# A change to a kernel

A Trainium2 kernel in raw Bass. Each change is traced through the code before it is run; then its result is given, and at the end why.

## The inputs

From the reference program:

~~~python
kernel_name = 'mk_decoder_preln_d4_seqx_r8_cc23e3'
~~~

The reference program's inputs, by name, type and shape:

~~~text
x: float32 [16, 100, 128]
ctx_768: float32 [16, 1444, 96]
mask_BxS_bf1: bool [16, 100]
mask_BxS2_bf1: bool [16, 1444]
L0_attn_ln_g: float32 [128]
L0_attn_ln_b: float32 [128]
L0_attn_w_qkv: float32 [384, 128]
L0_attn_b_qkv: float32 [384]
L0_attn_w_ent: float32 [1, 128]
L0_attn_b_ent: float32 [1]
L0_attn_w_out: float32 [128, 128]
L0_attn_b_out: float32 [128]
L0_xattn_Wq: float32 [128, 1024]
L0_xattn_Wk: float32 [96, 1024]
L0_xattn_Wv: float32 [96, 1024]
L0_xattn_Wo: float32 [1024, 128]
L0_xattn_bo: float32 [128]
L0_ffn_gate_w: float32 [128, 8]
L0_ffn_gate_b: float32 [8]
L0_ffn_w1: float32 [8, 128, 512]
L0_ffn_w3: float32 [8, 128, 512]
L0_ffn_w2: float32 [8, 512, 128]
L1_attn_w_attn: float32 [384, 128]
L1_attn_w_proj: float32 [128, 128]
L1_xattn_Wq: float32 [128, 128]
L1_xattn_bq: float32 [128]
L1_xattn_Wk: float32 [128, 96]
L1_xattn_bk: float32 [128]
L1_xattn_Wv: float32 [128, 96]
L1_xattn_bv: float32 [128]
L1_ffn_gate_w: float32 [16, 128]
L1_ffn_expert_bias: float32 [16]
L1_ffn_w1: float32 [16, 64, 128]
L1_ffn_b1: float32 [16, 64]
L1_ffn_w2: float32 [16, 128, 64]
L1_ffn_b2: float32 [16, 128]
L1_ffn_w3: float32 [16, 64, 128]
L1_ffn_b3: float32 [16, 64]
L1_ffn_sw1: float32 [128, 128]
L1_ffn_sb1: float32 [128]
L1_ffn_sw2: float32 [128, 128]
L1_ffn_sb2: float32 [128]
L1_ffn_sw3: float32 [128, 128]
L1_ffn_sb3: float32 [128]
L2_attn_q1_w: float32 [128, 128]
L2_attn_q2_w: float32 [128, 128]
L2_attn_k1_w: float32 [128, 128]
L2_attn_k2_w: float32 [128, 128]
L2_attn_v_w: float32 [256, 128]
L2_attn_c_w: float32 [128, 256]
L2_attn_subln_w: float32 [16]
L2_attn_lq1: float32 [8]
L2_attn_lk1: float32 [8]
L2_attn_lq2: float32 [8]
L2_attn_lk2: float32 [8]
L2_attn_bn_gamma: float32 [128]
L2_attn_bn_beta: float32 [128]
L2_xattn_wq: float32 [128, 128]
L2_xattn_bq: float32 [128]
L2_xattn_wk: float32 [96, 128]
L2_xattn_bk: float32 [128]
L2_xattn_wv: float32 [96, 128]
L2_xattn_bv: float32 [128]
L2_xattn_wo: float32 [128, 128]
L2_xattn_bo: float32 [128]
L2_ffn_router_w: float32 [8, 128]
L2_ffn_router_b: float32 [8]
L2_ffn_w1: float32 [8, 128, 512]
L2_ffn_b1: float32 [8, 512]
L2_ffn_w2: float32 [8, 512, 128]
L2_ffn_b2: float32 [8, 128]
L2_ffn_gamma: float32 [128]
L2_ffn_beta: float32 [128]
L3_attn_Wq: float32 [128, 128]
L3_attn_bq: float32 [128]
L3_attn_Wk: float32 [128, 128]
L3_attn_bk: float32 [128]
L3_attn_Wv: float32 [128, 128]
L3_attn_bv: float32 [128]
L3_attn_Wo: float32 [128, 128]
L3_attn_bo: float32 [128]
L3_xattn_Wq: float32 [128, 128]
L3_xattn_Wk: float32 [96, 128]
L3_xattn_Wv: float32 [96, 128]
L3_xattn_W_film_in: float32 [128, 256]
L3_xattn_b_film_in: float32 [256]
L3_xattn_W_film_out: float32 [128, 256]
L3_xattn_b_film_out: float32 [256]
L3_xattn_g_norm_in: float32 [128]
L3_xattn_b_norm_in: float32 [128]
L3_xattn_g_norm_out: float32 [128]
L3_xattn_b_norm_out: float32 [128]
L3_xattn_g_ffn: float32 [128]
L3_xattn_b_ffn: float32 [128]
L3_xattn_W1: float32 [128, 512]
L3_xattn_b1: float32 [512]
L3_xattn_W2: float32 [512, 128]
L3_xattn_b2: float32 [128]
L3_xattn_log_dt: float32 [128]
L3_xattn_A_re: float32 [128, 64]
L3_xattn_A_im: float32 [128, 64]
L3_xattn_C_re: float32 [128, 64]
L3_xattn_C_im: float32 [128, 64]
L3_xattn_D_skip: float32 [128]
L3_xattn_mod_gate: float32 []
L3_ffn_wg: float32 [8, 128]
L3_ffn_bg: float32 [8]
L3_ffn_Wgate: float32 [8, 512, 128]
L3_ffn_Wup: float32 [8, 512, 128]
L3_ffn_Wdown: float32 [8, 128, 512]
~~~

## The kernel

This version passes the check below. Parts that the changes do not touch are left out, as marked.

~~~python
import math
from contextlib import ExitStack
import numpy as np
import concourse.bass as bass
from concourse import mybir
F32 = mybir.dt.float32
BF16 = mybir.dt.bfloat16
F32R = mybir.dt.float32r
U8 = mybir.dt.uint8
ACT = mybir.ActivationFunctionType
ALU = mybir.AluOpType
AX = mybir.AxisListType
B, S, D = 16, 100, 128
# ... lines 14 to 16 left out
GT = GB * S
# ... lines 18 to 27 left out
class Semaphores:
    def __init__(self, made):
# ... lines 30 to 38 left out
        self.dve_done = made("dve_done")
# ... lines 40 to 69 left out
        self.probs_ready = made("probs_ready")
# ... lines 71 to 295 left out
def build(nc, dram, where, out):
# ... lines 297 to 320 left out
    ps = ctx.enter_context(nc.psum_tensor("ps", [128, 8, 512], F32))
# ... lines 322 to 327 left out
    ident_bf = sb("ident_bf", [128, 128], BF16)
    causal_bf = sb("causal_bf", [S, GT], BF16)
# ... lines 330 to 468 left out
    def bank(n, cols=GT, rows=128, at=0):
        return ps[0:rows, n, at:at + cols]
# ... lines 471 to 896 left out
    def _(act):
# ... lines 898 to 907 left out
        def self_attention(n):
# ... lines 909 to 976 left out
            def unit(u, par, first=False, last=False):
                for k in range(8):
                    act.wait_ge(s.shifted, 1)
                    act.sem_inc(s.shifted, -1)
                    nc.scalar.activation(probs[:, k % 2, :].rearrange("p (c t) -> p c t", c=2),
                                         ps[0:S, 2 * (k % 2):2 * (k % 2) + 2, 0:GT], ACT.Exp,
                                         scale=float(cfg["scale"])).then_inc(s.probs_ready, 1)
# ... lines 984 to 1276 left out
    def _(dve):
# ... lines 1278 to 2207 left out
        nc.vector.tensor_copy(ident_bf[:, :], W("const", "ident")).then_inc(s.dve_done, 1)
# ... lines 2209 to 2214 left out
        nc.vector.tensor_copy(causal_bf[:, :], W("const", "causal")).then_inc(s.dve_done, 1)
        dve.wait_ge(s.dve_done, 1)
        dve.sem_inc(s.dve_done, -1)
        dve.sem_inc(s.start_act, 1)
        dve.sem_inc(s.w_cross_free, 1)
        dve.sem_inc(ctx_free[0], 1)
        dve.sem_inc(ctx_free[1], 1)
        dve.sem_inc(s.stage_pe, 1)
        stages(layernorm, self_attention, cross_heads, cross_single, cross_narrow, feed_forward, film_block)
        dve.sem_inc(s.x_final, 1)
    @block.tensor
    def _(pe):
        mm = nc.tensor.matmul
        ident = W("const", "ident")
        def layernorm(src, eps=0, affine=None, add=False):
            pe.wait_ge(s.stage_pe, 1)
            pe.sem_inc(s.stage_pe, -1)
            for g in range(NG):
                mm(bank(g), W("const", "mean"), group(src, g), start=True, stop=True).then_inc(s.mean, 1)
            for g in range(NG):
                pe.wait_ge(s.squared, 1)
                pe.sem_inc(s.squared, -1)
                for j in range(GB):
                    ins = mm(bank(4 + g, 1, S, j), squares[:, GB * g + j, :], W("const", "mean")[:, 0:1], start=True, stop=True)
                ins.then_inc(s.variance, 1)
            for g in range(NG):
                pe.wait_ge(s.inverse_ready, 1)
                pe.sem_inc(s.inverse_ready, -1)
                mm(bank(g), W("const", "ones")[0:S, :], group(deviation, g)[0:S], start=True, stop=True).then_inc(s.inverse_spread, 1)
        def self_attention(n):
            cfg = SELF[SA[n]]
            nsm, vw, wst = cfg["nsm"], cfg["vw"], SA[n]
            pe.wait_ge(s.stage_pe, 1)
            pe.sem_inc(s.stage_pe, -1)
            if cfg.get("quant"):
                pe.wait_ge(s.magnitudes, 1)
                pe.sem_inc(s.magnitudes, -1)
                mm(ps[:, 0, 0:3], W("const", "ones"), col[:, 0:3], start=True, stop=True).then_inc(s.totals, 1)
            pe.wait_ge(s.stage_pe, 1)
            pe.sem_inc(s.stage_pe, -1)
            wqk, wv, wo = W(wst, "wqk"), W(wst, "wv"), W(wst, "wo")
            per = 4 // nsm
            for m in range(2 * nsm):
                for g in range(NG):
                    if m > 1:
                        pe.wait_ge(s.heads_read, 1)
                        pe.sem_inc(s.heads_read, -1)
                    mm(bank(4 * (m % 2) + g), wqk[:, m * 128:m * 128 + 128], group(xn, g), start=True, stop=True).then_inc(s.proj_full, 1)
                if cfg.get("unit"):
                    for g in range(NG):
                        pe.wait_ge(s.head_sq, 1)
                        pe.sem_inc(s.head_sq, -1)
                        mm(bank(4 * (m % 2) + g), W("const", "head_rows"), group(squares, g), start=True, stop=True).then_inc(s.head_norm, 1)
            pe.wait_ge(s.heads_read, 8)
            pe.sem_inc(s.heads_read, -8)
            if cfg.get("gate"):
                for b in range(B):
                    mm(bank(5, 1, S, b), W("const", "ones")[0:1, 0:S], W(wst, "bv")[:, 128:129], start=True, stop=False)
                    ins = mm(bank(5, 1, S, b), xn[:, b, :], wv[:, 128:129], start=False, stop=True)
                ins.then_inc(s.gate_logits, 1)
            def value_rows(u, i):
                pe.wait_ge(s.proj_free, 1)
                pe.sem_inc(s.proj_free, -1)
                if cfg["bias"]:
                    mm(bank(6, 16 * vw, S), W("const", "ones")[0:1, 0:S], W(wst, "bv")[:, 0:16 * vw], start=True, stop=False)
                mm(bank(6, 16 * vw, S), xn[:, per * u + i, :], wv[:, 0:16 * vw], start=not cfg["bias"],
                   stop=True).then_inc(s.proj_full, 1)
            def scores(k, par):
                slot, half = k // 2, k % 2
                i, sm = slot // nsm, slot % nsm
                q = q_rows[par][:, :].rearrange("p (m g t) -> p m g t", m=nsm, g=4)
                keys = k_diag[par][:, :].rearrange("p (m g j t) -> p m g j t", m=nsm, g=4, j=4)
                if k == 0:
                    for m in range(nsm):
                        pe.wait_ge(stack_loaded[m][par], 240)
                        pe.sem_inc(stack_loaded[m][par], -240)
                for c in range(2):
                    g, at = 2 * half + c, slice(S * i, S * i + S)
                    if cfg["causal"]:
                        mm(bank(2 * (k % 2) + c, GT, S), ident_bf[0:S, 0:S], causal_bf[:, :], start=True, stop=False)
                    last = mm(bank(2 * (k % 2) + c, GT, S), q[:, sm, g, at], keys[:, sm, g, :, at], start=not cfg["causal"], stop=True)
                last.then_inc(s.scores, 1)
            def turn(k, first):
                pe.wait_ge(s.probs_ready, 1)
                pe.sem_inc(s.probs_ready, -1)
                if not first:
                    pe.wait_ge(s.probsT_ready, 2)
                    pe.sem_inc(s.probsT_ready, -2)
                for c in range(2):
                    for j in range(4):
                        at = c * GT + j * S
                        last = mm(bank(4 + c, S, S, j * S), probs[:, k % 2, at:at + S], ident[0:S, 0:S], start=True, stop=True)
                    last.then_inc(s.turned, 1)
            def values(k, par):
                slot, half = k // 2, k % 2
                i, sm = slot // nsm, slot % nsm
                if half == 0:
                    pe.wait_ge(s.o_free, 1)
                    pe.sem_inc(s.o_free, -1)
                if half == 0 and sm == 0:
                    pe.wait_ge(s.v_ready, 1)
                    pe.sem_inc(s.v_ready, -1)
                for c in range(2):
                    for j in range(4):
                        h = 8 * half + 4 * c + j
                        at = 16 * (vw + 1) * i + h * (vw + 1)
                        last = mm(bank(7, vw + 1, S, h * (vw + 1)), probsT[:, k % 2, c * GT + j * S:c * GT + j * S + S],
                                  vaug[:, par, at:at + vw + 1], start=True, stop=True)
                if half == 1:
                    last.then_inc(s.o_full, 1)
            def features(par, c):
                if c == 0:
                    pe.wait_ge(s.y_ready, 1)
                    pe.sem_inc(s.y_ready, -1)
                pe.wait_ge(s.proj_free, 1)
                pe.sem_inc(s.proj_free, -1)
                for i in range(per):
                    at = 16 * vw * i + 128 * c
                    last = nc.tensor.transpose(bank(6, S, 128, i * S), y_tok[:, par, at:at + 128], ident[0:S, 0:S])
                last.then_inc(s.y_turned, 1)
            def project():
                pe.wait_ge(s.y_feat_ready, nsm)
                pe.sem_inc(s.y_feat_ready, -nsm)
                pe.wait_ge(s.proj_free, 1)
                pe.sem_inc(s.proj_free, -1)
                for c in range(nsm):
                    last = mm(bank(6, per * S), wo[:, 128 * c:128 * c + 128], y_feat[:, per * S * c:per * S * (c + 1)],
                              start=c == 0, stop=c == nsm - 1)
                last.then_inc(s.out_full, 1)
            def unit(u, par, first=False, last=False):
                for k in range(8):
                    turn(k, first and k == 0)
                    if k < 6:
                        scores(k + 2, par)
                    elif not last:
                        scores(k - 6, 1 - par)
                    if k > 0:
                        values(k - 1, par)
                    elif not first:
                        values(7, 1 - par)
                    if k in VALUES_AT[nsm] and not last:
                        value_rows(u + 1, VALUES_AT[nsm].index(k))
                    if not first and k in TURNS_AT[nsm]:
                        features(1 - par, k - TURNS_AT[nsm][0])
                    if not first and k == 5:
                        project()
            for i in range(per):
                value_rows(0, i)
            scores(0, 0)
            scores(1, 0)
            all_units(nsm, unit)
            pe.wait_ge(s.probsT_ready, 2)
            pe.sem_inc(s.probsT_ready, -2)
            values(7, 1)
            for c in range(nsm):
                features(1, c)
            project()
        def cross_single():
            pe.wait_ge(s.stage_pe, 1)
            pe.sem_inc(s.stage_pe, -1)
            pe.wait_ge(s.stage_pe, 1)
            pe.sem_inc(s.stage_pe, -1)
            count = [0]
            def side_bank():
                count[0] += 1
                pe.wait_ge(s.side_free, 1)
                pe.sem_inc(s.side_free, -1)
                return 6 + (count[0] - 1) % 2
            mm(bank(side_bank(), QR), W("ca1", "wq"), W("ca1", "wk"), start=True, stop=True).then_inc(s.side_full, 1)
            mm(bank(side_bank(), 1, QR), W("ca1", "wk"), W("ca1", "bq"), start=True, stop=True).then_inc(s.side_full, 1)
            pe.wait_ge(s.stage_pe, 1)
            pe.sem_inc(s.stage_pe, -1)
            def tail():
                k = side_bank()
                mm(bank(k, S, C + 1), W("const", "row96"), u_raw[:, 0, :], start=True, stop=True).then_inc(s.side_full, 1)
                pe.wait_ge(s.u_ready, 1)
                pe.sem_inc(s.u_ready, -1)
                k = side_bank()
                mm(bank(k, S), vfold1, u_rec[:, 0, :], start=True, stop=True).then_inc(s.side_full, 1)
            def prep(b):
                k = side_bank()
                mm(bank(k, S, QR), wfold1, xn[:, bass.ds(b + 1, 1), :], start=True, stop=True).then_inc(s.side_full, 1)
                pe.wait_ge(s.ctx_bf, 1)
                pe.sem_inc(s.ctx_bf, -1)
                pe.wait_ge(s.q_bf, 1)
                pe.sem_inc(s.q_bf, -1)
                for a, z in CHUNKS:
                    k = side_bank()
                    mm(bank(k, z - a, S), qa_bf[:, 0, :], ctxT_bf[:, a:z], start=True, stop=True).then_inc(s.side_full, 1)
                pe.wait_ge(s.maxima_ready, 1)
                pe.sem_inc(s.maxima_ready, -1)
                k = side_bank()
                nc.tensor.transpose(bank(k, S, C + HEADS), mrows1, ident[0:S, 0:S]).then_inc(s.side_full, 1)
            def scoresT(q, par):
                if q == 0:
                    pe.wait_ge(s.qa_ready, 1)
                    pe.sem_inc(s.qa_ready, -1)
                for j in range(4):
                    t = 4 * q + j
                    r = key_rows_of(t)
                    ins = mm(bank(q % 2, S, r, j * S), ctxT[par][:, 128 * t:128 * t + r], qa[par][:, 0, :], start=True, stop=True)
                ins.then_inc(s.scoresT, 1)
            def values(q, par, first):
                pe.wait_ge(s.pexp_ready, 1)
                pe.sem_inc(s.pexp_ready, -1)
                if q == 0 and not first:
                    pe.wait_ge(s.u_raw_ready, 1)
                    pe.sem_inc(s.u_raw_ready, -1)
                for j in range(4):
                    t = 4 * q + j
                    r = key_rows_of(t)
                    ins = mm(bank(2, S, C + 1), ctxk[par][0:r, t, :], pexp1[q % 3][0:r, j * S:j * S + S],
                             start=t == 0, stop=t == KT - 1, skip_group_check=True)
                if q == KT // 4 - 1:
                    ins.then_inc(s.u_full, 1)
# ... lines 2430 to 2922 left out
~~~

## The check

Each version is built for the chip and then run in the instruction-level simulator with its race detector on. The run must end, and the outputs must be finite and agree with the reference within bounds. A version can fail by a data race, a semaphore race, a deadlock, NaN or inf, wrong values, a read of memory that it has not written, or a refusal by the build. The simulator fills memory that was never written with NaN and refuses most reads of bytes that still belong to an earlier tile. The race detector takes semaphore waits and drains, with what follows from them, as order. Queue order serves between TensorE's matmuls and transposes, except in the row-tile case below; on another engine it does not order a compute instruction's write after an earlier compute instruction's read, whatever the distance. It also counts as data races, when nothing orders them, two engines on one PSUM bank and 32-partition quadrant, reads included; two matmuls from different row tiles of one tiling mode into one bank and quadrant; and two Pool instructions in which different Q7 cores both read or both write the same 16 partitions, the cores being counted from each operand's start partition. A wait on an engine's compute instruction covers its earlier compute instructions. Most reads of SBUF or PSUM bytes last written under another tensor's name are refused, padding included.

## Change 1, to the kernel above

~~~diff
--- before.py
+++ after.py
@@ -2341,9 +2341,14 @@
                     last = mm(bank(6, per * S), wo[:, 128 * c:128 * c + 128], y_feat[:, per * S * c:per * S * (c + 1)],
                               start=c == 0, stop=c == nsm - 1)
                 last.then_inc(s.out_full, 1)
+            def keep_warm(n):
+                for i in range(n):
+                    mm(bank(7, 224, S, 288), ident_bf[0:S, 0:S], causal_bf[:, 0:224], start=True, stop=True)
             def unit(u, par, first=False, last=False):
                 for k in range(8):
+                    keep_warm(4)
                     turn(k, first and k == 0)
+                    keep_warm(4)
                     if k < 6:
                         scores(k + 2, par)
                     elif not last:
~~~

### Trace

1. The diff, hunk by hunk.
 - New helper `keep_warm(n)`: n matmuls into `bank(7, 224, S, 288)`, which is `ps[0:100, 7, 288:512]`. Stationary operand `ident_bf[0:S, 0:S]`, moving operand `causal_bf[:, 0:224]`, `start=True, stop=True`, no semaphore touched.
 - In `unit`, `keep_warm(4)` before `turn(k, ...)` and again after it, for k = 0 to 7: 64 matmuls a unit into bank 7, partitions 0 to 99.

2. Are the operands legal and written? `bank(4 + g)` against `group(xn, g)` for `4 * (m % 2) + g` gives four groups of 4·100 = 400 columns, so `GT` is 400 and 0:224 lies inside `causal_bf`. Both operands are BF16, K = 100, M = 100, N = 224. The output ends at 288 + 224 = 512, the last fp32 of the bank, so one matmul stays in one bank. `nc.vector.tensor_copy(ident_bf[:, :], ...)` and `nc.vector.tensor_copy(causal_bf[:, :], ...)` write both names on DVE before `dve.sem_inc(s.stage_pe, 1)`. The few lines between those copies are left out, but the self-attention prologue waits on other engines' work well after them. Nothing found.

3. Do the new columns overwrite attention outputs? `values` writes `bank(7, vw + 1, S, h * (vw + 1))` for h up to 15, so columns 0 to 16(vw+1). `features` takes `16 * vw * i + 128 * c` with c below nsm, so 16·vw = 128·nsm and vw = 8·nsm. For nsm = 1 the end is 144; for nsm = 2 it is 272. Both lie below 288, so the data is disjoint.

4. Does `start=True` spoil an accumulation? The Trainium skill's PSUM page says that such a matmul clears the has_written bits, not the data, over the whole bank in the written quadrants. Every matmul of `values` has `start=True, stop=True`, so no partial sum is open in bank 7. Values survive.

5. Is bank 7 free of other engines when `keep_warm` runs for the first time? In the projection, m odd uses banks 4 to 7; `pe.wait_ge(s.heads_read, 8)` collects the last reads before the units. At k = 0 and k = 1 of the first unit bank 7 has no finished result for a reader. At k = 1 `values(0, par)` waits `s.o_free`, then writes heads 0 to 7. This stretch closes on the `heads_read` wait.

6. Next trip, k = 2: `keep_warm`, `turn(2)`, `keep_warm`, `scores(4)`, then `values(1, par)` with half = 1. Its end is `last.then_inc(s.o_full, 1)`, which hands bank 7 to a consumer on another engine. PSUM results can leave only through VectorE or ScalarE, and `s.o_free` is the consumer's return signal. PE's next wait on it is in `values` with `half == 0`, that is `values(2, par)` at k = 3.

7. What stands between `values(1)` and that wait? At k = 3: `keep_warm(4)`, `turn(3)`, `keep_warm(4)`, `scores(5)`, then `values(2)`. The first four matmuls come straight after k = 2's tail. Could that tail order them? `value_rows`, `features` and `project` occur only at listed k and wait on `s.proj_free`, `s.y_ready` or `s.y_feat_ready`, which concern bank 6 and y. In the first unit, `not first` removes `features` and `project`. `VALUES_AT` is left out, but `value_rows` waits only for bank 6 to be free, not for the drain of bank 7.

8. Could `turn(3)` order the second batch? It waits `s.probs_ready`, incremented by the ScalarE Exp, which reads banks 0 to 3, and `s.probsT_ready`, for the copies of banks 4 and 5. Neither is a stated release of bank 7, and the first batch precedes both waits anyway.

9. Does it matter that columns differ? The PSUM page says that a TensorE write and a ScalarE or VectorE read in one bank and quadrant collide even at disjoint columns, and that guarding goes by bank and quadrant. Both sides use partitions 0 to 99. The check counts this as a data race.

10. Repeats: the same gap opens after `values(3)` at k = 4, `values(5)` at k = 6 and `values(7)` at the next unit's k = 0, each followed by an unguarded `keep_warm` at the next k. `keep_warm` takes no count from any semaphore, so no deadlock or semaphore race is added.

11. Weighing: values stay right, operands are legal, no count changes. The one fault is bank 7 written by PE between `o_full` and the `o_free` wait, against the reader of the attention output. First met at k = 3 of the first unit. The consumer's code is left out, but the o_full/o_free pair shows its window. The forecast is a data race by PSUM bank conflict.

Verdict before the run: it fails with a data race (chance of passing: 3 in 100).

### Result

The version failed with a data race.

~~~text
PsumBankConflict: PSUM bank conflict (core 0): DVE READ(ps) and the earlier PE WRITE(ps) both use PSUM bank 7, partitions 0-31, and nothing orders them: the earlier instruction is PE instruction #190 and engine DVE is only synchronized with PE instructions through #184.
Prior Instruction I-19139 :  PE Matmult out=[dt.float32@ps_set+3872:[[4096, 100], [1, 224]]] in=[dt.bfloat16@causal_bf_set:[[400, 100], [1, 224]], dt.bfloat16@ident_bf_set:[[128, 100], [1, 100]]] start_tensor_calc=True stop_tensor_calc=True tile_size=(128, 128) tile_position=(0, 0) 
Current Instruction I-10003 : DVE Reciprocal out=[dt.float32@arena_set+4384:[[22200, 100], [1, 16]]] in=[dt.float32@ps_set+3592:[[4096, 100], [9, 16]]]  update:S[dve_done]++1
~~~

## Trying a fix

Step 7 found it: DVE's Reciprocal reads bank 7 from 3592 (3584 + 8, step 9, so `vw` 8) while PE #190 writes 3872 (3584 + 288). DVE's order ends at #184, likely `o_full`'s matmul. Odd k gets another bank, after `turn`'s wait.

~~~diff
--- before.py
+++ after.py
@@ -2342,12 +2342,13 @@
                               start=c == 0, stop=c == nsm - 1)
                 last.then_inc(s.out_full, 1)
-            def keep_warm(n):
+            def keep_warm(n, to, at):
                 for i in range(n):
-                    mm(bank(7, 224, S, 288), ident_bf[0:S, 0:S], causal_bf[:, 0:224], start=True, stop=True)
+                    mm(bank(to, 224, S, at), ident_bf[0:S, 0:S], causal_bf[:, 0:224], start=True, stop=True)
             def unit(u, par, first=False, last=False):
                 for k in range(8):
-                    keep_warm(4)
+                    if k % 2 == 0:
+                        keep_warm(4, 7, 288)
                     turn(k, first and k == 0)
-                    keep_warm(4)
+                    keep_warm(4 + 4 * (k % 2), 2 * (k % 2), 0)
                     if k < 6:
                         scores(k + 2, par)
~~~

At even k bank 7 is PE's: `values` took `o_free` one k earlier, or, in the first unit, nothing has been handed over. After `turn(k)` the Exp of k has left bank `2 * (k % 2)`, which `scores(k + 2)` rewrites with no further wait. All 64 matmuls stay and no count changes. The remaining risk is a left-out reader of a score bank after the last unit's Exp, which is unlikely. Chance of passing: 91 in 100.

The patched version passed the check.

The pass confirms the cure in the simulator; the patched version was not run on a chip. No wait was added and 64 fillers a unit remain, but at odd k none precedes `turn`: 16 of them moved behind it. "`scores(k + 2)` rewrites with no further wait" holds for k < 6; k = 6 runs `scores(k - 6, 1 - par)`, which waits on `stack_loaded`, and in the last unit no `scores` follows k = 6 or k = 7. For those fillers the try rests on `turn`'s waits and on left-out lines.

## Why change 1 failed

The deciding rule, in the check and the Trainium skill's PSUM page, is that two engines conflict by bank and 32-partition quadrant. Before the change, the units wrote bank 7 only in `values`, whose `s.o_free` wait at `half == 0` kept PE out while DVE read. A run on a chip could go wrong where accesses overlap: the page reports `PSUM_COLLISION` and mostly wrong read data, disjoint columns included (this kernel on a chip: not run).

The trace in hindsight. The cause was reached. Steps 6 and 7 decided it, and step 9 supplied the bank-and-quadrant rule. The recount holds: 288 + 224 = 512, 16·9 = 144, 16·17 = 272, and 8·8 = 64 matmuls a unit.

Step 8 rested on left-out lines when it called the `s.probsT_ready` producers copies of banks 4 and 5. Steps 6 and 11 inferred the consumer, also left out; the message now names DVE and a Reciprocal. The message names no trip, so k = 3 of the first unit remains likely only. The patched version's pass fits step 10, which put the filler of each gap at an odd k (5, 7 and 1).

To carry over. When matmuls are added to a PSUM bank that another engine also uses, check that they are ordered before or after each of its accesses to the quadrants they write; disjoint columns in the same quadrants give no protection.
